# Rescheduling of the FP4 weight-decode, split and prefetch steps in the attention phase's four-quad PLAN

A Trainium2 kernel in raw Bass, reviewed for correctness before it was run.

## The reference

~~~python
import numpy as np
import jax
import jax.numpy as jnp
def _softmax(x, axis=-1):
    return jax.nn.softmax(x, axis=axis)
def _gelu(x):
    return jax.nn.gelu(x, approximate=True)
def _silu(x):
    return jax.nn.silu(x)
def _sigmoid(x):
    return jax.nn.sigmoid(x)
def _layernorm(x, axis=-1, eps=1e-05):
    m = jnp.mean(x, axis=axis, keepdims=True)
    v = jnp.var(x, axis=axis, keepdims=True)
    return (x - m) / jnp.sqrt(v + eps)
def _scatter_add(tgt, idx, src, axis=0):
    return tgt.at[idx].add(src)
def _segment_sum(src, seg, n):
    return jax.ops.segment_sum(src, seg, n)
kernel_name = 'mk_adaln_ffn_d1_seqx_r4_790bca'
def setup_inputs(seed: int=0):
    np.random.seed(seed)
    _w = jnp.asarray
    def _rec_inputs():
        import jax
        import jax.numpy as jnp
        _rk = jax.random.key(seed)
        x = 7.22e-05 + 1 * jax.random.normal(jax.random.fold_in(_rk, 1), (8, 256, 512), jnp.float32)
        _lenS = 256 - jax.random.randint(jax.random.fold_in(_rk, 7), (8,), 0, max(1, 256 // 4) + 1, jnp.int32)
        _lenS2 = 256 - jax.random.randint(jax.random.fold_in(_rk, 8), (8,), 0, max(1, 256 // 4) + 1, jnp.int32)
        cond_2048 = jax.random.bernoulli(jax.random.fold_in(_rk, 11), 0.8975, (8, 512)).astype(jnp.float32)
        return (x, cond_2048)
    x, cond_2048 = _rec_inputs()
    def _L0_cond_setup():
        import jax, jax.numpy as jnp
        import numpy as np
        import math
        D_MODEL = 256
        NUM_HEAD = 16
        NEG_INF = -1e+30
        key = jax.random.key(seed)
        k_x, k_m, k_q, k_k, k_v = jax.random.split(key, 5)
        B, C, T = (4, D_MODEL, 512)
        x = jax.random.normal(k_x, (B, C, T), dtype=jnp.float32)
        mask = (jax.random.uniform(k_m, (B, T)) < 0.9).astype(jnp.float32)
        limit = math.sqrt(6.0 / (C + C))
        Wq = jax.random.uniform(k_q, (C, C), minval=-limit, maxval=limit, dtype=jnp.float32)
        Wk = jax.random.uniform(k_k, (C, C), minval=-limit, maxval=limit, dtype=jnp.float32)
        Wv = jax.random.uniform(k_v, (C, C), minval=-limit, maxval=limit, dtype=jnp.float32)
        b = jnp.zeros((1,), dtype=jnp.float32)
        return {'x': x, 'mask': mask, 'Wq': Wq, 'Wk': Wk, 'Wv': Wv, 'b': b}
    _L0_cond_all = _L0_cond_setup()
    _L0_cond_in = {k: v for k, v in _L0_cond_all.items() if k in ('Wq', 'Wk', 'Wv', 'b')}
    del _L0_cond_all
    def _L0_ffn_setup():
        import jax, jax.numpy as jnp
        import numpy as np
        BLOCK_SIZE = 32
        HIDDEN_SIZE = 512
        MLP_DIM = 4096
        NVFP4_LUT = jnp.array([0.0, 0.5, 1.0, 1.5, 2.0, 3.0, 4.0, 6.0, 0.0, -0.5, -1.0, -1.5, -2.0, -3.0, -4.0, -6.0], dtype=jnp.float32)
        def dequant_nvfp4(W_packed, scales, block=BLOCK_SIZE):
            N = W_packed.shape[0]
            low = W_packed & 15
            high = W_packed >> 4 & 15
            idx = jnp.stack([low, high], axis=-1).reshape(N, -1)
            vals = NVFP4_LUT[idx]
            K = vals.shape[1]
            vals = vals.reshape(N, K // block, block) * scales[:, :, None]
            return vals.reshape(N, K)
        key = jax.random.key(seed)
        ks = jax.random.split(key, 7)
        x = jax.random.normal(ks[0], (4, 32, HIDDEN_SIZE), dtype=jnp.float32)
        gate_W_packed = jax.random.randint(ks[1], (MLP_DIM, HIDDEN_SIZE // 2), 0, 64, dtype=jnp.int32)
        gate_scales = jax.random.uniform(ks[2], (MLP_DIM, HIDDEN_SIZE // BLOCK_SIZE), dtype=jnp.float32) * 0.1 + 0.001
        up_W_packed = jax.random.randint(ks[3], (MLP_DIM, HIDDEN_SIZE // 2), 0, 64, dtype=jnp.int32)
        up_scales = jax.random.uniform(ks[4], (MLP_DIM, HIDDEN_SIZE // BLOCK_SIZE), dtype=jnp.float32) * 0.1 + 0.001
        down_W_packed = jax.random.randint(ks[5], (HIDDEN_SIZE, MLP_DIM // 2), 0, 64, dtype=jnp.int32)
        down_scales = jax.random.uniform(ks[6], (HIDDEN_SIZE, MLP_DIM // BLOCK_SIZE), dtype=jnp.float32) * 0.1 + 0.001
        return {'x': x, 'gate_W_packed': gate_W_packed, 'gate_scales': gate_scales, 'up_W_packed': up_W_packed, 'up_scales': up_scales, 'down_W_packed': down_W_packed, 'down_scales': down_scales}
    _L0_ffn_all = _L0_ffn_setup()
    _L0_ffn_in = {k: v for k, v in _L0_ffn_all.items() if k in ('gate_W_packed', 'gate_scales', 'up_W_packed', 'up_scales', 'down_W_packed', 'down_scales')}
    del _L0_ffn_all
    return {'x': x, 'cond_2048': cond_2048, 'L0_cond_Wq': _L0_cond_in['Wq'], 'L0_cond_Wk': _L0_cond_in['Wk'], 'L0_cond_Wv': _L0_cond_in['Wv'], 'L0_cond_b': _L0_cond_in['b'], 'L0_ffn_gate_W_packed': _L0_ffn_in['gate_W_packed'], 'L0_ffn_gate_scales': _L0_ffn_in['gate_scales'], 'L0_ffn_up_W_packed': _L0_ffn_in['up_W_packed'], 'L0_ffn_up_scales': _L0_ffn_in['up_scales'], 'L0_ffn_down_W_packed': _L0_ffn_in['down_W_packed'], 'L0_ffn_down_scales': _L0_ffn_in['down_scales']}
def reference(x, cond_2048, L0_cond_Wq, L0_cond_Wk, L0_cond_Wv, L0_cond_b, L0_ffn_gate_W_packed, L0_ffn_gate_scales, L0_ffn_up_W_packed, L0_ffn_up_scales, L0_ffn_down_W_packed, L0_ffn_down_scales):
    import jax
    import jax.numpy as jnp
    def _L0_cond_ref(x, mask, Wq, Wk, Wv, b):
        import jax, jax.numpy as jnp
        import numpy as np
        import math
        D_MODEL = 256
        NUM_HEAD = 16
        NEG_INF = -1e+30
        B, C, T = x.shape
        H = NUM_HEAD
        Dh = C // H
        def proj(W):
            y = jnp.einsum('oc,bct->bto', W, x)
            return y.reshape(B, T, H, Dh).transpose(0, 2, 1, 3)
        Q, K, V = (proj(Wq), proj(Wk), proj(Wv))
        att = jnp.einsum('bhqd,bhkd->bhqk', Q, K) * (1.0 / math.sqrt(Dh))
        att = att + b[0]
        m = mask[:, None, None, :]
        att = att * m + (1.0 - m) * NEG_INF
        att = jax.nn.softmax(att, axis=-1)
        y = jnp.einsum('bhqk,bhkd->bhqd', att, V)
        y = y.transpose(0, 2, 1, 3).reshape(B, T, C)
        return y.transpose(0, 2, 1)
    def _L0_ffn_ref(x, gate_W_packed, gate_scales, up_W_packed, up_scales, down_W_packed, down_scales):
        import jax, jax.numpy as jnp
        import numpy as np
        BLOCK_SIZE = 32
        HIDDEN_SIZE = 512
        MLP_DIM = 4096
        NVFP4_LUT = jnp.array([0.0, 0.5, 1.0, 1.5, 2.0, 3.0, 4.0, 6.0, 0.0, -0.5, -1.0, -1.5, -2.0, -3.0, -4.0, -6.0], dtype=jnp.float32)
        def dequant_nvfp4(W_packed, scales, block=BLOCK_SIZE):
            N = W_packed.shape[0]
            low = W_packed & 15
            high = W_packed >> 4 & 15
            idx = jnp.stack([low, high], axis=-1).reshape(N, -1)
            vals = NVFP4_LUT[idx]
            K = vals.shape[1]
            vals = vals.reshape(N, K // block, block) * scales[:, :, None]
            return vals.reshape(N, K)
        B, S, H = x.shape
        xt = x.reshape(B * S, H)
        Wg = dequant_nvfp4(gate_W_packed, gate_scales)
        Wu = dequant_nvfp4(up_W_packed, up_scales)
        Wd = dequant_nvfp4(down_W_packed, down_scales)
        gate = jnp.einsum('th,nh->tn', xt, Wg)
        up = jnp.einsum('th,nh->tn', xt, Wu)
        gelu = jnp.tanh(0.7978845608028654 * (gate + 0.044715 * gate ** 3)) * gate * 0.5 + gate * 0.5
        inter = gelu * up
        out = jnp.einsum('tn,hn->th', inter, Wd)
        return out.reshape(B, S, H)
    x = x + _L0_ffn_ref(_L0_cond_ref(x, cond_2048, L0_cond_Wq, L0_cond_Wk, L0_cond_Wv, L0_cond_b), L0_ffn_gate_W_packed, L0_ffn_gate_scales, L0_ffn_up_W_packed, L0_ffn_up_scales, L0_ffn_down_W_packed, L0_ffn_down_scales)
    return x
_drawn_inputs = setup_inputs
def setup_inputs(seed=0):
    import zlib
    import numpy as np
    out = dict(_drawn_inputs(seed))
    spreads = {}
    factors = {}
    for name, (base, spread) in spreads.items():
        noise = np.random.default_rng([zlib.crc32(name.encode()), seed]).standard_normal(out[name].shape)
        drawn = base * np.exp(spread * noise) if base else spread * noise
        out[name] = jnp.asarray(drawn.astype(out[name].dtype))
    for name, factor in factors.items():
        out[name] = (out[name] * factor).astype(out[name].dtype)
    return out
~~~

## The kernel before

This version passed the check below.

Parts that the change does not touch are left out, as marked.

~~~python
from contextlib import ExitStack
import concourse.bass as bass
import numpy as np
from concourse import mybir
P = 128
B, C, T = 8, 256, 512
F = 4096
NHEAD, DH = 16, 16
CK = C // P
TT = T // P
BLOCK = 32
QUADS = NHEAD // 4
UNIT_HEADS = P // DH
HALF = 64
SLOTS = NHEAD // 2
SEED_ROW = 48
MAX_ROW = 51
STACK_ROWS = 53
SEED_Q = 1024.0
MASK_K = 32768.0
MAX_K = 16.0
SCORE_SCALE = DH ** -0.5
Y_SCALE = 64.0
W_SCALE = 64.0
I_SCALE = 64.0
CODE_SCALE = 2.0 ** 14
GROUPS = 4
UNITS = F // P // GROUPS
CHUNKS = B * C // 512
WORDS = 2 * P + 2 * P + 256
DQ_STEPS = 4
STACK_DMAS = 10
MAX_DMAS = 4
def build(nc, x, mask, bias, wq, wk, wv, packed, scales, out):
    f32, f16, u32 = mybir.dt.float32, mybir.dt.float16, mybir.dt.uint32
    ALU, ACT, AX = mybir.AluOpType, mybir.ActivationFunctionType, mybir.AxisListType
    ctx = ExitStack()
    with ctx:
        def sb(name, shape, dt):
            return ctx.enter_context(nc.sbuf_tensor(name, shape, dt))
        def ps(name, shape, dt):
            return ctx.enter_context(nc.psum_tensor(name, shape, dt))
        def sem(name):
            return ctx.enter_context(nc.semaphore(name))
        y_hi = sb("y_hi", [P, TT, B * C], f16)
        y_lo = sb("y_lo", [P, TT, B * C], f16)
        w_even = [sb("w_even_hi", [P, UNITS, 2, WORDS], f16), sb("w_even_lo", [P, UNITS, 2, WORDS], f16)]
        dq_packed = sb("dq_packed", [P, WORDS], u32)
        dq_scales = sb("dq_scales", [P, WORDS], f32)
        dq_code = sb("dq_code", [P, WORDS], u32)
        dq_sign = sb("dq_sign", [P, WORDS], u32)
        dq_mag = sb("dq_mag", [P, WORDS], u32)
        dq_w = sb("dq_w", [P, 2, WORDS], f32)
        big = sb("big", [P, 8192], f32)
        p_exp = big[:, :].rearrange("p (k e i q) -> p k e i q", k=TT, e=2, i=2)
        acc = big[:, :].rearrange("p (r h) -> p r h", h=T)
        wide = sb("wide", [P, 2 * UNITS * 2 * WORDS], f16)
        half = UNITS * 2 * WORDS
        w_odd = [wide[:, i * half:(i + 1) * half].rearrange("p (u e w) -> p u e w", u=UNITS, e=2) for i in range(2)]
        stack = NHEAD * T
        q_stack = wide[:, 0:stack].rearrange("p (b s q) -> p b s q", b=2, q=T)
        k_stack = wide[:, stack:2 * stack].rearrange("p (b s q) -> p b s q", b=2, q=T)
        v_words = TT * NHEAD * 32
        v_rows = wide[:, 2 * stack:2 * stack + 2 * v_words].bitcast(f32).rearrange(
            "p (k h d) -> p k h d", k=TT, h=NHEAD)
        parts = wide[:, 2 * stack + 2 * v_words:].rearrange("p (u n q) -> p u n q", u=2, q=T)
        qk = [[[parts[:, u, 2 * s + i, :] for i in range(2)] for u in range(2)] for s in range(2)]
        weights = [w_even, w_odd]
        small = sb("small", [P, 2560], f32)
        x_in = small[:, 0:1024].rearrange("p (k t) -> p k t", k=CK)
        w_parts = [[small[:, 1024 + i * 512:1024 + (i + 1) * 512].bitcast(f16).rearrange(
            "p (e k o) -> p e k o", e=2, k=CK)[:, e] for e in range(2)] for i in range(3)]
        gelu = small[:, 0:1024].rearrange("p (i t) -> p i t", i=2)
        inter = small[:, 1024:2048].rearrange("p (i t) -> p i t", i=2)
        av_sb = sb("av_sb", [P, T], f32)
        y_f = sb("y_f", [P, TT, 64], f32)
        y_rec = sb("y_rec", [P, TT, 4], f32)
        maxima = sb("maxima", [P, 2, 16], f32)
        max_rows = [sb("max_hi", [16, P], f16), sb("max_lo", [16, P], f16)]
        ident = sb("ident", [P, P], f32)
        any_key = sb("any_key", [P, B], f32)
        any_now = sb("any_now", [P, 1], f32)
        in_hi = sb("in_hi", [P, 2, T], f16)
        in_lo = sb("in_lo", [P, 2, T], f16)
        x_parts = [in_hi, in_lo]
        w_proj = [big[:, 6400 + i * 512:6400 + (i + 1) * 512].rearrange("p (k o) -> p k o", k=CK) for i in range(3)]
        mask_all = big[:, 0:B * T]
        mask_b = big[0:B, 4096:4608]
        mask_s = big[0:B, 4608:5120]
        any_b = big[0:B, 5120:5121]
        bias_b = big[0:B, 5121:5122]
        bias_s = big[0:B, 5122:5123]
        bias_hi = big[0:B, 5124:5125].bitcast(f16)[:, 0:1]
        bias_lo = big[0:B, 5125:5126]
        seed = big[0:B, 5632:5632 + 768].bitcast(f16).rearrange("b (r t) -> b r t", r=3)
        seed_dram = nc.dram_tensor("seed_rows", [B, 3, T], f16, kind="Internal").ap()
        qk_dram = nc.dram_tensor("qk_parts", [2, 4, DH, UNIT_HEADS, T], f16, kind="Internal").ap()
        psum = ps("psum", [P, 8, 512], f32)
        p_score, p_max, p_av, p_misc = psum[:, 0:4, :], psum[:, 4:6, :], psum[:, 6, :], psum[:, 7, :]
        p_gate, p_up = [psum[:, 4, :], psum[:, 0, :]], [psum[:, 5, :], psum[:, 1, :]]
        p_out = [psum[:, n, :] for n in (2, 3, 6, 7)]
        proj_in = [sem(f"proj_in{i}") for i in range(3)]
        ident_in = sem("ident_in")
        mask_in = sem("mask_in")
        masks_in = sem("masks_in")
        seed_in = sem("seed_in")
        setup = sem("setup")
        fixed = sem("fixed")
        dve_own = sem("dve_own")
        any_set = sem("any_set")
        seed_out = sem("seed_out")
        x_loaded = sem("x_loaded")
        x_hi_s = sem("x_hi_s")
        x_lo_s = sem("x_lo_s")
        wp_hi_s = sem("wp_hi_s")
        wp_lo_s = sem("wp_lo_s")
        qk_proj = sem("qk_proj")
        qk_hi = sem("qk_hi")
        qk_lo = sem("qk_lo")
        v_proj = sem("v_proj")
        v_ready = sem("v_ready")
        qk_out = [sem("qk_out0"), sem("qk_out1")]
        stack_in = [sem("stack_in0"), sem("stack_in1")]
        max_mm = sem("max_mm")
        max_red = sem("max_red")
        max_t = sem("max_t")
        max_hi_s = sem("max_hi_s")
        max_lo_s = sem("max_lo_s")
        max_in = sem("max_in")
        score_mm = sem("score_mm")
        exp_done = sem("exp_done")
        av_done = sem("av_done")
        av_out = sem("av_out")
        y_t = sem("y_t")
        y_rec_s = sem("y_rec_s")
        y_norm = sem("y_norm")
        y_hi_s = sem("y_hi_s")
        y_lo_s = sem("y_lo_s")
        dq_in = sem("dq_in")
        dq_step = sem("dq_step")
        scaled = sem("scaled")
        w_f_s = sem("w_f_s")
        w_hi_s = sem("w_hi_s")
        w_lo_s = sem("w_lo_s")
        acc_in = sem("acc_in")
        gate_mm = sem("gate_mm")
        up_mm = sem("up_mm")
        gelu_s = sem("gelu_s")
        inter_s = sem("inter_s")
        in_hi_s = sem("in_hi_s")
        in_lo_s = sem("in_lo_s")
        down_mm = sem("down_mm")
        sum_mm = sem("sum_mm")
        acc_add = sem("acc_add")
        stored = sem("stored")
        act_spare = nc.scalar.alloc_register("act_spare")
        pool_spare = nc.gpsimd.alloc_register("pool_spare")
        block = ctx.enter_context(nc.Block())
        AHEAD = 10
        PLAN = (
            "F1 A2 m A3 m AO m S00 S01 V1a d0 m m S10 V1b V1h m S11 m Y S20 MT MH XH YN m m ML S21 A0 m m A1 m "
            "S30 m S31 m Q0a m Q0b m Q0h Q0l",
            "X A2 m S00 m d1 K0a K0b m ws K0h S01 m S10 m A3 K0l AO m m S11 Y m MT MH ML S20 m S21 m Q1a YN m Q1b "
            "Q1h m S30 Q1l A0 m m A1 m S31 m",
            "S00 d2 K1a m S01 m K1b K1h m S10 m F0 K1l S11 m A2 m d3 A3 MT AO m MH m S20 ML Y m S21 m V0a YN m "
            "S30 m S31 A0 m m A1 m m",
            "S00 m S01 m A2 m m V0b S10 V0h m m A3 m AO S11 m MT m S20 m Y YN MH m ML G1 S21 m S30 A0 m S31 U m "
            "A1 m m wh",
        )
        WORK = ("Q0", "K0", "Q1", "K1", "V0", "V1")
        def plan(g, first, last):
            tile = AHEAD + sum(steps.split().count("m") for steps in PLAN[:g])
            for step in PLAN[g].split():
                if step in ("A2", "A3", "AO", "Y", "YN") and first and g == 0:
                    continue
                if step in ("MT", "MH", "ML") and last and g == QUADS - 1:
                    continue
                if step == "F1" and not first:
                    continue
                if last and (step in ("X", "XH", "F0", "G1") or step[0:2] in WORK and step[0:2] != "V1"):
                    continue
                if step == "m":
                    quad, at = 1 + tile // 16, tile % 16
                    tile += 1
                    if not (last and quad >= QUADS):
                        yield step, (quad, at)
                else:
                    yield step, None
        def of_batch(b, g):
            return (b, g) if g < 4 else (b + 1, g - 4)
        def of_side(side, g):
            return side if g < 4 else 1 - side
        def head_of(g, e, i):
            return 8 * (g // 2) + 4 * e + 2 * (g % 2) + i
        def batches(eng, body):
            for b in range(B):
                body(b, b % 2, b == 0, b == B - 1)
        def wait_from(eng, sem, value):
            if not isinstance(value, int) or value > 0:
                eng.wait_ge(sem, value)
        def chunks(eng, body):
            for g in range(GROUPS):
                if g == 0:
                    body(0, 0)
                with eng.Fori(1 if g == 0 else 0, CHUNKS) as t:
                    body(g, t)
        def wait_apart(eng, spare, sem, value):
            eng.wait_ge(sem, value)
            eng.reg_mov(spare, 0)
        def unit_of(w, u):
            return w[:, u] if isinstance(u, int) else w[:, bass.ds(u, 1)].rearrange("p u e w -> p (u e) w")
        def pair(value):
            return float(np.array([value, value], np.float16).view(np.float32)[0])
        def load_x(sp, b):
            sp.dma_start(x_in, x[b].rearrange("(k p) t -> p k t", p=P)).then_inc(x_loaded, 16)
        def load_unit(sp, n, count):
            wait_from(sp, w_f_s, count)
            sp.dma_start(dq_packed[:, :], packed[n]).then_inc(dq_in, 16)
            sp.dma_start(dq_scales[:, :], scales[n].unsqueeze(1).broadcast_to([8, 16, WORDS])).then_inc(dq_in, 16)
        def store_qk(sp, b, u, side):
            sp.wait_ge(qk_lo, 4 * b + 2 * u + side + 1)
            for n in (2 * side, 2 * side + 1):
                sp.dma_start(qk_dram[u, n].rearrange("r h q -> h r q"), parts[:, u, n]).then_inc(qk_out[u], 16)
        def fill_stack(sp, b, side, u, again):
            sp.wait_ge(qk_out[u], 64 * b + 64)
            if again:
                sp.wait_ge(score_mm, 32 * (b - 2) + 16 * u + 16)
            slots = slice(4 * u, 4 * u + 4)
            for e in range(2):
                r, heads = HALF * e, slice(4 * e, 4 * e + 4)
                sp.dma_start(q_stack[r:r + 32, side, slots, :],
                             qk_dram[u, 0:1, :, heads].broadcast_to([2, DH, 4, T])).then_inc(stack_in[u], 16)
                sp.dma_start(q_stack[r + 32:r + 48, side, slots, :], qk_dram[u, 1, :, heads]).then_inc(stack_in[u], 16)
                sp.dma_start(k_stack[r:r + 32, side, slots, :], qk_dram[u, 2:4, :, heads]).then_inc(stack_in[u], 16)
                sp.dma_start(k_stack[r + 32:r + 48, side, slots, :], qk_dram[u, 2, :, heads]).then_inc(stack_in[u], 16)
                sp.dma_start(k_stack[r + SEED_ROW:r + SEED_ROW + 3, side, slots, :],
                             seed_dram[b].unsqueeze(1).broadcast_to([3, 4, T])).then_inc(stack_in[u], 16)
        def move_max(sp, b, side, g):
            sp.wait_ge(max_lo_s, 4 * b + g + 1)
            for e in range(2):
                for i in range(2):
                    r = HALF * e + MAX_ROW + i
                    sp.dma_start(q_stack[r:r + 1, side, 2 * g:2 * g + 2, :].rearrange(
                        "o h (t q) -> o (h t) q", q=P), max_rows[i][8 * e:8 * e + 8, :]).then_inc(max_in, 16)
        def weight_f(pool, n):
            pool.wait_ge(dq_step, DQ_STEPS * n + DQ_STEPS)
            pool.wait_ge(scaled, n + 1)
            wait_from(pool, w_lo_s, n)
            nc.gpsimd.tensor_tensor(dq_w[:, :, :], dq_code[:, :].bitcast(f16).rearrange("p (w e) -> p e w", e=2),
                                    dq_scales[:, :].unsqueeze(1).broadcast_to([P, 2, WORDS]),
                                    ALU.mult).then_inc(w_f_s, 1)
        def weight_scale(act, n):
            act.wait_ge(dq_in, 32 * n + 32)
            nc.scalar.activation(dq_scales[:, :], dq_scales[:, :], ACT.Copy,
                                 scale=CODE_SCALE * W_SCALE).then_inc(scaled, 1)
        def weight_lo(pool, n, w, u):
            wait_apart(pool, pool_spare, w_hi_s, n + 1)
            nc.gpsimd.tensor_tensor(unit_of(w[1], u), dq_w[:, :, :], unit_of(w[0], u),
                                    ALU.subtract).then_inc(w_lo_s, 1)
        def weight_hi(act, n, w, u):
            wait_apart(act, act_spare, w_f_s, n + 1)
            nc.scalar.copy(unit_of(w[0], u), dq_w[:, :, :]).then_inc(w_hi_s, 1)
        def decode(dve, n, k):
            done = DQ_STEPS * n
            if k == 0:
                dve.wait_ge(dq_in, 32 * n + 32)
                wait_from(dve, w_f_s, n)
                nc.vector.scalar_tensor_tensor(out=dq_code[:, :], in0=dq_packed[:, :], scalar=12, in1=dq_packed[:, :],
                                               op0=ALU.logical_shift_left, op1=ALU.bitwise_or).then_inc(dq_step, 1)
            elif k == 1:
                dve.wait_ge(dq_step, done + 1)
                nc.vector.tensor_scalar(dq_sign[:, :], dq_code[:, :], 12, 0x80008000, ALU.logical_shift_left,
                                        ALU.bitwise_and).then_inc(dq_step, 1)
            elif k == 2:
                nc.vector.tensor_scalar(dq_mag[:, :], dq_code[:, :], 9, 0x0E000E00, ALU.logical_shift_left,
                                        ALU.bitwise_and).then_inc(dq_step, 1)
            elif k == 3:
                dve.wait_ge(dq_step, done + 3)
                nc.vector.tensor_tensor(dq_code[:, :], dq_sign[:, :], dq_mag[:, :],
                                        ALU.bitwise_or).then_inc(dq_step, 1)
        @block.sync
        def _(sp):
            load_x(sp, 0)
            for i, w in enumerate((wq, wk, wv)):
                sp.dma_start(w_proj[i], w.rearrange("(k p) o -> p k o", p=P)).then_inc(proj_in[i], 16)
            load_unit(sp, 0, 0)
            sp.wait_ge(setup, 4)
            sp.wait_ge(fixed, 2)
            sp.dma_start(seed_dram, seed).then_inc(seed_out, 16)
            store_qk(sp, 0, 0, 0)
            store_qk(sp, 0, 0, 1)
            sp.wait_ge(x_lo_s, 1)
            sp.wait_ge(v_proj, 1)
            load_x(sp, 1)
            sp.wait_ge(seed_out, 16)
            fill_stack(sp, 0, 0, 0, False)
            move_max(sp, 0, 0, 0)
            def body(b, side, first, last):
                for g in range(QUADS):
                    for step, _ in plan(g, first, last):
                        if step == "ML":
                            nb, ng = of_batch(b, g + 1)
                            move_max(sp, nb, of_side(side, g + 1), ng)
                        elif step == "X":
                            if b + 2 < B:
                                sp.wait_ge(x_lo_s, b + 2)
                                load_x(sp, b + 2)
                        elif step[0:2] in WORK and step[0] != "V" and step[2] == "l":
                            store_qk(sp, b + 1, int(step[1]), "QK".index(step[0]))
                        elif step == "F0":
                            fill_stack(sp, b + 1, 1 - side, 0, not first)
                        elif step == "F1":
                            fill_stack(sp, b, side, 1, False)
                        elif step == "G1":
                            fill_stack(sp, b + 1, 1 - side, 1, not first)
                        elif step == "U":
                            load_unit(sp, b + 1, b + 1)
            batches(sp, body)
            sp.wait_ge(av_done, 16 * B)
            for r in range(CHUNKS):
                sp.dma_start(acc[:, 4 * r:4 * r + 4, :],
                             x.rearrange("b (k p) t -> p (b k) t", p=P)[:, 4 * r:4 * r + 4, :]).then_inc(acc_in, 16)
            with sp.Fori(UNITS + 1, GROUPS * UNITS) as n:
                load_unit(sp, n, n)
            for r in range(4 * CHUNKS):
                sp.wait_ge(acc_add, 4 * (GROUPS - 1) * CHUNKS + r + 1)
                sp.dma_start(out[r * P:(r + 1) * P, :], acc[:, r, :]).then_inc(stored, 16)
            sp.wait_ge(stored, 16 * 4 * CHUNKS)
        @block.gpsimd
        def _(pool):
            for e in range(2):
                nc.gpsimd.memset(k_stack[HALF * e + 32:HALF * e + 64].bitcast(f32), pair(MAX_K)).then_inc(fixed, 1)
                pool.wait_ge(fixed, e + 1)
            nc.gpsimd.memset(v_rows[:, :, :, :], 0.0).then_inc(fixed, 1)
            pool.wait_ge(fixed, 3)
            nc.gpsimd.memset(v_rows[:, :, :, DH:DH + 1], 1.0 / Y_SCALE).then_inc(fixed, 1)
            pool.wait_ge(fixed, 4)
            nc.gpsimd.memset(ident[:, :], 0.0).then_inc(ident_in, 1)
            pool.wait_ge(ident_in, 1)
            nc.gpsimd.affine_select(out=ident[:, :], in_=ident[:, :], compare_op=ALU.not_equal, fill=1.0, base=0,
                                    pattern=[[-1, P]], channel_multiplier=1).then_inc(ident_in, 1)
            def split_y(b, g):
                q = 4 * b + g
                hi, lo = (y[:, :, bass.ds(b * C + (g // 2) * P, P)].rearrange(
                    "p t (e l c) -> p t e l c", e=2, l=2)[:, :, :, g % 2, :] for y in (y_hi, y_lo))
                f = y_f[:, :, :].rearrange("p t (e c) -> p t e c", e=2)
                wait_apart(pool, pool_spare, y_norm, q + 1)
                nc.gpsimd.tensor_copy(hi, f).then_inc(y_hi_s, 1)
                wait_apart(pool, pool_spare, y_hi_s, q + 1)
                nc.gpsimd.tensor_tensor(lo, f, hi, ALU.subtract).then_inc(y_lo_s, 1)
            def x_low(b):
                pool.wait_ge(x_hi_s, b + 1)
                nc.gpsimd.tensor_tensor(x_parts[1][:, :, :], x_in, x_parts[0][:, :, :],
                                        ALU.subtract).then_inc(x_lo_s, 1)
            x_low(0)
            def body(b, side, first, last):
                for g in range(QUADS):
                    for step, _ in plan(g, first, last):
                        if step == "YN":
                            split_y(*((b, g - 1) if g else (b - 1, 3)))
                        elif step == "XH":
                            x_low(b + 1)
                        elif step == "d3":
                            weight_f(pool, b)
                        elif step == "wh":
                            weight_lo(pool, b, weights[0], b)
            batches(pool, body)
# ... lines 368 to 374 left out
        def _(act):
# ... lines 376 to 420 left out
            def body(b, side, first, last):
                for g in range(QUADS):
                    q = 4 * b + g
                    for step, arg in plan(g, first, last):
                        if step[0] == "S":
# ... lines 426 to 428 left out
                            nc.scalar.activation(p_exp[:, k, :, i], p_score[:, 2 * i:2 * i + 2, :], ACT.Exp,
                                                 scale=SCORE_SCALE).then_inc(exp_done, 1)
                        elif step == "AO":
                            copy_av(q - 1)
                        elif step == "MH":
                            max_part(*of_batch(b, g + 1), False)
                        elif step[0:2] in WORK and step[2] == "h":
# ... lines 436 to 438 left out
                            else:
                                qk_part(b + 1, "QK".index(step[0]), u, False, p_misc)
                        elif step == "XH":
                            x_high(b + 1)
                        elif step == "ws":
                            weight_scale(act, b)
                        elif step == "wh":
                            weight_hi(act, b, weights[0], b)
            def copy_av(q):
# ... lines 448 to 475 left out
        def _(dve):
# ... lines 477 to 539 left out
            def body(b, side, first, last):
                if not last:
                    nc.vector.tensor_copy(any_now[:, :], any_key[:, bass.ds(b + 1, 1)]).then_inc(any_set, 1)
                for g in range(QUADS):
                    for step, arg in plan(g, first, last):
                        if step == "m":
                            reduce_maximum(*of_batch(b, arg[0]), arg[1])
                        elif step == "ML":
                            max_part(*of_batch(b, g + 1))
                        elif step == "YN":
                            normalise(4 * b + g - 1)
                        elif step[0:2] in WORK and step[2] == "l":
# ... lines 552 to 583 left out
        def _(pe):
# ... lines 585 to 680 left out
            def body(b, side, first, last):
                misc = (max_lo_s, 4 * b + 1)
                for g in range(QUADS):
                    q = 4 * b + g
                    for step, arg in plan(g, first, last):
# ... lines 686 to 689 left out
                        elif step == "m":
                            nb, ng = of_batch(b, arg[0])
                            max_tile(nb, of_side(side, arg[0]), ng, arg[1])
                        elif step in ("A2", "A3"):
                            product_v(*((b, g - 1) if g else (b - 1, 3)), int(step[1]))
                        elif step in ("A0", "A1"):
                            product_v(b, g, int(step[1]))
                        elif step == "Y":
                            transpose_y(q - 1)
                        elif step == "MT":
                            pe.wait_ge(*misc)
                            transpose_maxima(*of_batch(b, g + 1))
                            misc = (max_lo_s, q + 2)
                        elif step[0:2] in WORK and step[2] in "ab":
                            u, piece = int(step[1]), "ab".index(step[2])
                            if piece == 0:
                                pe.wait_ge(*misc)
                            if step == "V1a":
                                pe.wait_ge(wp_lo_s, 3)
                                pe.wait_ge(x_lo_s, b + 1)
# ... lines 710 to 769 left out
def kernel(**inputs):
# ... lines 771 to 794 left out
    args = {k: nc.dram_tensor(k, v.shape, mybir.dt.from_np(v.dtype), kind="ExternalInput").ap()
            for k, v in arrays.items()}
    out = nc.dram_tensor("out", (B * C, T), mybir.dt.float32, kind="ExternalOutput").ap()
# ... lines 798 to 802 left out
~~~

## The change

While attention runs for each batch, the kernel prepares one FFN weight unit in the background: four integer decode steps on VectorE, a scale and a high part on ScalarE, a product and a low part on GpSimd. This version shifts the decode steps one place later, so that the crowded first quad carries none and the last step falls early in quad 3. It also issues the next unit's load earlier in quad 3 and puts a weight-split step at the end of quad 2, to spread the background work more evenly under the score and exponent work.

~~~diff
--- before.py
+++ after.py
@@ -157,15 +157,15 @@
         pool_spare = nc.gpsimd.alloc_register("pool_spare")
         block = ctx.enter_context(nc.Block())
         AHEAD = 10
         PLAN = (
-            "F1 A2 m A3 m AO m S00 S01 V1a d0 m m S10 V1b V1h m S11 m Y S20 MT MH XH YN m m ML S21 A0 m m A1 m "
+            "F1 A2 m A3 m AO m S00 S01 V1a m m S10 V1b V1h m S11 m Y S20 MT MH XH YN m m ML S21 A0 m m A1 m "
             "S30 m S31 m Q0a m Q0b m Q0h Q0l",
-            "X A2 m S00 m d1 K0a K0b m ws K0h S01 m S10 m A3 K0l AO m m S11 Y m MT MH ML S20 m S21 m Q1a YN m Q1b "
+            "X A2 m S00 m d0 K0a K0b m ws K0h S01 m S10 m A3 K0l AO m m S11 Y m MT MH ML S20 m S21 m Q1a YN m Q1b "
             "Q1h m S30 Q1l A0 m m A1 m S31 m",
-            "S00 d2 K1a m S01 m K1b K1h m S10 m F0 K1l S11 m A2 m d3 A3 MT AO m MH m S20 ML Y m S21 m V0a YN m "
-            "S30 m S31 A0 m m A1 m m",
-            "S00 m S01 m A2 m m V0b S10 V0h m m A3 m AO S11 m MT m S20 m Y YN MH m ML G1 S21 m S30 A0 m S31 U m "
+            "S00 d1 K1a m S01 m K1b K1h m S10 m F0 K1l S11 m A2 m d2 A3 MT AO m MH m S20 ML Y m S21 m V0a YN m "
+            "S30 m S31 A0 m m A1 m m wh",
+            "S00 m S01 d3 m A2 m m V0b S10 V0h m m A3 m AO S11 m MT m S20 m Y YN MH m ML U G1 S21 m S30 A0 m S31 m "
             "A1 m m wh",
         )
         WORK = ("Q0", "K0", "Q1", "K1", "V0", "V1")
         def plan(g, first, last):
~~~

## The check

The check is the build for the chip, then a run in the instruction-level simulator with its race detector on. The run must end, and the outputs must be finite and agree with the reference within bounds. The ways it can end:

A. it passes
B. a data race: two accesses to the same memory (SBUF, PSUM or DRAM) that nothing orders, a PSUM bank conflict among them
C. a semaphore race: a wait that different increments can meet, or an increment or clear that is not ordered with a wait and can change what the wait sees
D. deadlock or hang: instructions wait on each other for ever, whether the build finds the cycle, the simulator stops, or the run times out
E. NaN or inf turns up in an output or on the way
F. wrong values: finite, but they differ from the reference by more than the check allows
G. a read of memory that was never written or still holds another tile's data, or an access out of bounds
H. the build refuses the kernel: no space, an operand or instruction that the hardware rules do not allow, or a check of the builder such as low-precision accumulation
I. the chip stops the program with an error

## The review, before the run

Only the `PLAN` strings change. Every engine walks the same strings in order, so the risk lies in the order of waits within each engine and in the number of times each step occurs.

**Weight chain, step by step (least trusted).** For unit n the chain is:
- VectorE `d0`..`d3` raise `dq_step` to 4n+4.
- GpSimd, at token `d3`, runs `weight_f`, which raises `w_f_s`.
- ScalarE, at token `wh`, runs `weight_hi`, which waits for `w_f_s` at n+1 and raises `w_hi_s`.
- GpSimd, at token `wh`, runs `weight_lo`, which waits for `w_hi_s` at n+1 and raises `w_lo_s`.

So `d3` must come before `wh` in GpSimd's program. Before the change, `d3` stood in quad 2 and the only `wh` ended quad 3. Now `d3` is in quad 3 (`"S00 m S01 d3 m A2 ..."`), and quad 2 ends in `"A1 m m wh"`. The old `wh` at the end of quad 3 also remains. `plan` filters neither token, and both handlers use `b` as the unit each time.

Trace b = 0:
- GpSimd before the loop runs only memsets, `affine_select` and `x_low(0)`, so `w_f_s` is 0. It then does `XH` and the `YN` steps of quads 0 to 2. At quad 2's `wh` it enters `weight_lo(pool, 0, ...)` and executes `wait_apart(pool, pool_spare, w_hi_s, n + 1)`, which needs `w_hi_s >= 1`.
- ScalarE reaches the same `wh` and executes `wait_apart(act, act_spare, w_f_s, n + 1)`, which needs `w_f_s >= 1`.
- The only raise of `w_f_s` is in `weight_f`, which GpSimd reaches at quad 3's `d3`, behind the wait it is stuck on. The only raise of `w_hi_s` is in `weight_hi`, behind ScalarE's wait.

This is a two-engine cycle, and no timing breaks it. VectorE finishing `d3` would not help, because GpSimd would still not reach `weight_f`. ScalarE never starts quad 3's exponentials, so TensorE starves. SP stops at or before `U`, where `load_unit` waits for `w_f_s >= 1`. The Trainium skill's "Debugging Trainium Hangs" lists unsatisfiable semaphore waits as a kernel-level cause of hangs; this is one.

The counts are wrong as well. Two `wh` tokens per batch would give 16 raises of `w_hi_s` and `w_lo_s` over 8 batches, where the n+1 waits expect 8. If the cycle were absent, later waits would be met by surplus increments and stale halves could be used. The run does not get that far.

**Decode order on VectorE.** `d0`, `d1`, `d2`, `d3` keep their relative order. `d1` waits for 4n+1, `d2` follows it, and `d3` waits for 4n+3 before overwriting `dq_code`. Safe.

**`dq_scales`.** `ws` still follows the load through `dq_in >= 32n+32`, and `weight_f` waits for `scaled >= n+1`. Safe.

**Earlier `U`.** `load_unit(sp, b + 1, b + 1)` waits for `w_f_s >= b+1`. `weight_f` itself waits for `dq_step` and `scaled`, so `dq_packed` and `dq_scales` are free by then. The move ahead of `G1` adds no cycle of its own, since `d3` is early in quad 3 and does not need the half of the next batch's stack that `G1` fills. Safe in isolation.

**`dq_w` reuse.** `weight_f` waits for `w_lo_s >= n`, and `weight_lo` follows `weight_hi`. This is sound with one `wh` per unit.

**PSUM, stacks, maxima.** The tokens `S`, `A`, `m`, `MT`, `MH`, `ML`, `Y` and `YN` keep their order, and the number of `m` per quad is unchanged, so `AHEAD` indexing still holds. No shapes, dtypes or numerics change.

**Race before the hang.** Up to quad 2 of the first batch, the only difference is that decode steps run later on buffers private to the weight chain. No new conflicting pair is visible there.

Chances: A 2%, B 2%, C 2%, D 92%, E 0%, F 1%, G 1%, H 0%, I 0%.
Forecast: D.

## The result

The version deadlocked.

~~~text
DeadlockException: Deadlock detected!
simulate(): machine quiescent with 33 timeline(s) still parked — deadlock:
  core 0 I-1212: parked on SemWait { wait: SyncWait { sync_type: semaphore, id: 144, ant_name: Some("w_f_s"), wait_mode: sem_ge_imm, wait_value: Some(1), wait_reg: None }, receive_overhead_ns: 8 }
  core 0 I-1214: parked on DeviceAcquire { device: Engine { engine: Activation, component: WAIT_STAGE }, role: OTHER, parts: DeviceParts { mask: 65535, mode: 0 } }
  core 0 I-139: parked on SemWait { wait: SyncWait { sync_type: semaphore, id: 130, ant_name: Some("max_lo_s"), wait_mode: sem_ge_imm, wait_value: Some(5), wait_reg: None }, receive_overhead_ns: 0 }
  core 0 I-3057: parked on SemWait { wait: SyncWait { sync_type: semaphore, id: 126, ant_name: Some("max_mm"), wait_mode: sem_ge_imm, wait_value: Some(79), wait_reg: None }, receive_overhead_ns: 7 }
  core 0 I-3059: parked on DeviceAcquire { device: Engine { engine: DVE, component: WAIT_STAGE }, role: OTHER, parts: DeviceParts { mask: 65535, mode: 0 } }
  core 0 I-3061: parked on DeviceAcquire { device: Engine { engine: DVE, component: WAIT_STAGE }, role: OTHER, parts: DeviceParts { mask: 65535, mode: 0 } }
  core 0 I-5435: parked on DeviceAcquire { device: Engine { engine: PE, component: WAIT_STAGE }, role: OTHER, parts: DeviceParts { mask: 65535, mode: 0 } }
  core 0 I-5435: parked on SemWait { wait: SyncWait { sync_type: semaphore, id: 133, ant_name: Some("exp_done"), wait_mode: sem_ge_imm, wait_value: Some(25), wait_reg: None }, receive_overhead_ns: 29 }
  core 0 I-5436: parked on DeviceAcquire { device: Engine { engine: PE, component: WAIT_STAGE }, role: OTHER, parts: DeviceParts { mask: 65535, mode: 0 } }
  core 0 I-5438: parked on DeviceAcquire { device: Engine { engine: PE, component: WAIT_STAGE }, role: OTHER, parts: DeviceParts { mask: 65535, mode: 0 } }
  core 0 I-5440: parked on DeviceAcquire { device: Engine { engine: PE, component: WAIT_STAGE }, role: OTHER, parts: DeviceParts { mask: 65535, mode: 0 } }
  core 0 I-5442: parked on DeviceAcquire { device: Engine { engine: PE, component: WAIT_STAGE }, role: OTHER, parts: DeviceParts { mask: 65535, mode: 0 } }
  core 0 I-5443: parked on DeviceAcquire { device: Engine { engine: PE, component: WAIT_STAGE }, role: OTHER, parts: DeviceParts { mask: 65535, mode: 0 } }
  core 0 I-5444: parked on DeviceAcquire { device: Engine { engine: PE, component: WAIT_STAGE }, role: OTHER, parts: DeviceParts { mask: 65535, mode: 0 } }
[cut]
~~~

## The repair

A later version passed the same check. Against the failing version:

~~~diff
--- before.py
+++ after.py
@@ -157,19 +157,19 @@
         pool_spare = nc.gpsimd.alloc_register("pool_spare")
         block = ctx.enter_context(nc.Block())
         AHEAD = 10
         PLAN = (
             "F1 A2 m A3 m AO m S00 S01 V1a m m S10 V1b V1h m S11 m Y S20 MT MH XH YN m m ML S21 A0 m m A1 m "
             "S30 m S31 m Q0a m Q0b m Q0h Q0l",
             "X A2 m S00 m d0 K0a K0b m ws K0h S01 m S10 m A3 K0l AO m m S11 Y m MT MH ML S20 m S21 m Q1a YN m Q1b "
             "Q1h m S30 Q1l A0 m m A1 m S31 m",
             "S00 d1 K1a m S01 m K1b K1h m S10 m F0 K1l S11 m A2 m d2 A3 MT AO m MH m S20 ML Y m S21 m V0a YN m "
-            "S30 m S31 A0 m m A1 m m wh",
+            "S30 m S31 A0 m m A1 m m",
             "S00 m S01 d3 m A2 m m V0b S10 V0h m m A3 m AO S11 m MT m S20 m Y YN MH m ML U G1 S21 m S30 A0 m S31 m "
             "A1 m m wh",
         )
         WORK = ("Q0", "K0", "Q1", "K1", "V0", "V1")
         def plan(g, first, last):
             tile = AHEAD + sum(steps.split().count("m") for steps in PLAN[:g])
             for step in PLAN[g].split():
                 if step in ("A2", "A3", "AO", "Y", "YN") and first and g == 0:
                     continue
~~~

## Why

**The fault.** The change adds a second `wh`, at the end of quad 2 (`"S30 m S31 A0 m m A1 m m wh"`). The same change moves the last decode step `d3` from quad 2 to quad 3 (`"S00 m S01 d3 m A2 ..."`). `plan` filters neither token, and both `wh` handlers always work on unit `b`. In each batch the unit is therefore to be split before its product has been made.

**Code order, batch 0.** On GpSimd, quad 2's `wh` comes first. It calls `weight_lo` with n = 0, whose first act is `wait_apart(pool, pool_spare, w_hi_s, n + 1)`. Quad 3's `d3` comes later and calls `weight_f`, the only raise of `w_f_s` printed. On ScalarE, quad 2's `wh` calls `weight_hi`: first `wait_apart(act, act_spare, w_f_s, n + 1)`, then the copy that raises `w_hi_s`.

So ScalarE waits for `w_f_s >= 1`, whose raise lies on GpSimd behind quad 2's `wh`. GpSimd waits there for `w_hi_s >= 1`, whose raise lies on ScalarE behind its own wait. Neither can move.

**The message.**
- `w_f_s` with wait value 1 is `weight_hi` for n = 0. The neighbouring I-1214 is parked on the Activation engine.
- Each quad has eight `S` tokens, and each raises `exp_done` once. Quads 0 to 2 give 24, and ScalarE stops there. The wait for 25 on `exp_done` is the first exponential of quad 3, which never runs.
- `max_lo_s` with value 5 fits SP's `move_max`: `4 * b + g + 1` with the next batch's (1, 0), at quad 3's `ML`. SP is thus held before it reaches `U`. Quad 3's `MH` on ScalarE, which stands before `ML` in the schedule, is behind the blocked `wh`.
- `max_mm` with value 79 fits VectorE in quad 3. If 26 tiles precede the loop and each raises the semaphore once, three quads of 16 `m` give 74, and 79 is the fifth `m` of quad 3, after `d3`. By that count VectorE had already passed the last decode step and the cycle still held. The 26 and the single raise rest on `AHEAD = 10` and on lines left out.

**The repair.** It deletes one token, the `wh` at the end of quad 2. GpSimd then reaches `d3` with nothing of unit 0 pending, and `weight_f` raises `w_f_s`. At the end of quad 3 ScalarE passes its wait and raises `w_hi_s`, and GpSimd runs `weight_lo`. This cures the order and silences nothing, since no wait or check is altered. It also restores one raise of `w_hi_s` and `w_lo_s` per unit. With two tokens, eight batches would give 16 raises against waits that expect 8. What that surplus would do was not run.

The repaired version keeps the rest of the change: `d0`, `d1`, `d2` and `d3` one place later, and `U` ahead of `G1`. It passed, so neither `U` nor the shift of the decode steps taken without the extra `wh` is at fault.

**Not settled.** The tool text is cut. GpSimd's parked wait on `w_hi_s` is not among the printed lines and is inferred from the code. Whether the extra `wh` would also have failed with `d3` left in quad 2 was not run.

## On a chip

Yes, the chip would hang too: the two engines wait on semaphores that, in the code printed, only the other raises, each behind its own wait. This rests on the code order and on the Trainium skill's "Debugging Trainium Hangs", which names an unsatisfiable set of semaphore waits as a kernel-level cause of hangs; no chip run is shown.

## The review in hindsight

The review was right, both in letter and cause. The deciding step was to write out the chain `dq_step`, `w_f_s`, `w_hi_s`, `w_lo_s` and then place each token in each engine's own program. That showed quad 2's `wh` ahead of quad 3's `d3` on GpSimd, the only engine that raises `w_f_s` in the code printed. It also noted that VectorE finishing `d3` would not help, which the `max_mm` wait for 79 bears out under the stated count.

Two places are looser than the code allows. The review says "SP stops at or before `U`", while the token order `ML U G1` and `move_max`'s `4 * b + g + 1` put the stop at `ML`, where the message shows a wait for 5. The review also lists quad 0's `YN` among GpSimd's steps in batch 0, which `plan` skips when `first and g == 0`. Neither touches the conclusion. The review's statements that the moved `U` and the later decode steps are safe agree with the repaired version, which keeps both and passes.

## What to carry to other kernels

When several engines walk one shared schedule, moving or adding a token changes the program of every engine that handles it. For each moved token, list the semaphore it waits on, find the token that raises it, and check that, in the raising engine's own order, the raise does not stand behind a wait that itself depends, directly or through other engines, on the moved token. Count how often each token occurs per trip, because a stage that uses `n + 1` waits needs exactly one raise per unit.
